# Sharing the gating multiply of the fourth layer's edge sweep between VectorE and ScalarE

A Trainium2 kernel in raw Bass, reviewed for correctness before it was run.

## The reference

~~~python
import numpy as np
import jax
import jax.numpy as jnp
def _softmax(x, axis=-1):
    return jax.nn.softmax(x, axis=axis)
def _gelu(x):
    return jax.nn.gelu(x, approximate=True)
def _silu(x):
    return jax.nn.silu(x)
def _sigmoid(x):
    return jax.nn.sigmoid(x)
def _layernorm(x, axis=-1, eps=1e-05):
    m = jnp.mean(x, axis=axis, keepdims=True)
    v = jnp.var(x, axis=axis, keepdims=True)
    return (x - m) / jnp.sqrt(v + eps)
def _scatter_add(tgt, idx, src, axis=0):
    return tgt.at[idx].add(src)
def _segment_sum(src, seg, n):
    return jax.ops.segment_sum(src, seg, n)
kernel_name = 'mk_gnn_resnorm_d4_gnn_r8_49c298'
def setup_inputs(seed: int=0):
    np.random.seed(seed)
    _w = jnp.asarray
    def _rec_inputs():
        import jax
        import jax.numpy as jnp
        _gk = jax.random.key(seed)
        x = -0.0005121 + 1.001 * jax.random.normal(jax.random.fold_in(_gk, 1), (12500, 32), jnp.float32)
        _s = jax.random.randint(jax.random.fold_in(_gk, 2), (200000,), 0, 12500, jnp.int32)
        _d = jax.random.randint(jax.random.fold_in(_gk, 3), (200000,), 0, 12500, jnp.int32)
        _loop = jnp.arange(12500, dtype=jnp.int32)
        src = jnp.concatenate([_s, _d, _loop])
        dst = jnp.concatenate([_d, _s, _loop])
        _o = jnp.argsort(dst, stable=True)
        src = src[_o]
        dst = dst[_o]
        edge_attr_32 = -8.16379e-05 + 0.999858 * jax.random.normal(jax.random.fold_in(_gk, 12), (412500, 32), jnp.float32)
        edge_weight = jax.random.uniform(jax.random.fold_in(_gk, 14), (412500,), jnp.float32, 0.0, 1)
        return (x, src, dst, edge_attr_32, edge_weight)
    x, src, dst, edge_attr_32, edge_weight = _rec_inputs()
    def _L0_gnn_setup():
        import jax, jax.numpy as jnp
        import numpy as np
        N_NODES = 12500
        N_EDGES = 200000
        D_FEAT = 32
        key = jax.random.key(seed)
        k1, k2, k3 = jax.random.split(key, 3)
        features = jax.random.normal(k1, (N_NODES, D_FEAT), dtype=jnp.float32)
        src = jax.random.randint(k2, (N_EDGES,), 0, N_NODES, dtype=jnp.int64)
        dst = jax.random.randint(k3, (N_EDGES,), 0, N_NODES, dtype=jnp.int64)
        return {'features': features, 'src': src, 'dst': dst}
    _L0_gnn_all = _L0_gnn_setup()
    _L0_gnn_in = {k: v for k, v in _L0_gnn_all.items() if k in ()}
    del _L0_gnn_all
    def _L1_gnn_setup():
        import jax, jax.numpy as jnp
        import numpy as np
        N_NODES = 12500
        N_EDGES = 400000
        D = 32
        N_LAYERS = 5
        def _gine_layer(x, edge_attr, src, dst, eps_l, W1_l, b1_l, W2_l, b2_l, n_nodes):
            msg = jax.nn.relu(x[src] + edge_attr)
            agg = jax.ops.segment_sum(msg, dst, num_segments=n_nodes)
            h = (1.0 + eps_l) * x + agg
            h = jax.nn.relu(h @ W1_l.T + b1_l)
            return h @ W2_l.T + b2_l
        key = jax.random.key(seed)
        ks = jax.random.split(key, 8)
        x = jax.random.normal(ks[0], (N_NODES, D), dtype=jnp.float32)
        edge_attr = jax.random.normal(ks[1], (N_EDGES, D), dtype=jnp.float32)
        edge_index = jax.random.randint(ks[2], (2, N_EDGES), 0, N_NODES, dtype=jnp.int64)
        eps = jnp.zeros((N_LAYERS,), dtype=jnp.float32)
        scale = 1.0 / np.sqrt(D)
        W1 = jax.random.normal(ks[3], (N_LAYERS, D, D), dtype=jnp.float32) * scale
        b1 = jax.random.normal(ks[4], (N_LAYERS, D), dtype=jnp.float32) * scale
        W2 = jax.random.normal(ks[5], (N_LAYERS, D, D), dtype=jnp.float32) * scale
        b2 = jax.random.normal(ks[6], (N_LAYERS, D), dtype=jnp.float32) * scale
        return {'x': x, 'edge_attr': edge_attr, 'eps': eps, 'W1': W1, 'b1': b1, 'W2': W2, 'b2': b2, 'edge_index': edge_index}
    _L1_gnn_all = _L1_gnn_setup()
    _L1_gnn_in = {k: v for k, v in _L1_gnn_all.items() if k in ('eps', 'W1', 'b1', 'W2', 'b2')}
    del _L1_gnn_all
    def _L2_gnn_setup():
        import jax, jax.numpy as jnp
        import numpy as np
        N_NODES = 12500
        N_EDGES = 200000
        F_IN = 32
        F_OUT = 32
        key = jax.random.key(seed)
        kx, kr, kc, kv, kw = jax.random.split(key, 5)
        x = jax.random.normal(kx, (N_NODES, F_IN), dtype=jnp.float32)
        rows = jnp.sort(jax.random.randint(kr, (N_EDGES,), 0, N_NODES, dtype=jnp.int64))
        cols = jax.random.randint(kc, (N_EDGES,), 0, N_NODES, dtype=jnp.int64)
        vals = jax.random.uniform(kv, (N_EDGES,), dtype=jnp.float32)
        weight = jax.random.normal(kw, (F_IN, F_OUT), dtype=jnp.float32) / np.sqrt(F_IN)
        return {'x': x, 'rows': rows, 'cols': cols, 'vals': vals, 'weight': weight}
    _L2_gnn_all = _L2_gnn_setup()
    _L2_gnn_in = {k: v for k, v in _L2_gnn_all.items() if k in ('weight',)}
    del _L2_gnn_all
    def _L3_gnn_setup():
        import jax, jax.numpy as jnp
        import numpy as np
        N_NODES = 12500
        N_EDGES = 250000
        C = 32
        key = jax.random.key(seed)
        k1, k2, k3, k4 = jax.random.split(key, 4)
        x = jax.random.normal(k1, (N_NODES, C), dtype=jnp.float32)
        edge_index = jax.random.randint(k2, (2, N_EDGES), 0, N_NODES, dtype=jnp.int64)
        initrange = 0.1
        w_src = jax.random.uniform(k3, (C,), dtype=jnp.float32, minval=-initrange, maxval=initrange)
        w_tgt = jax.random.uniform(k4, (C,), dtype=jnp.float32, minval=-initrange, maxval=initrange)
        gate_bias = jnp.zeros((1,), dtype=jnp.float32)
        return {'x': x, 'edge_index': edge_index, 'w_src': w_src, 'w_tgt': w_tgt, 'gate_bias': gate_bias}
    _L3_gnn_all = _L3_gnn_setup()
    _L3_gnn_in = {k: v for k, v in _L3_gnn_all.items() if k in ('w_src', 'w_tgt', 'gate_bias')}
    del _L3_gnn_all
    return {'x': x, 'src': src, 'dst': dst, 'edge_attr_32': edge_attr_32, 'edge_weight': edge_weight, 'L1_gnn_eps': _L1_gnn_in['eps'], 'L1_gnn_W1': _L1_gnn_in['W1'], 'L1_gnn_b1': _L1_gnn_in['b1'], 'L1_gnn_W2': _L1_gnn_in['W2'], 'L1_gnn_b2': _L1_gnn_in['b2'], 'L2_gnn_weight': _L2_gnn_in['weight'], 'L3_gnn_w_src': _L3_gnn_in['w_src'], 'L3_gnn_w_tgt': _L3_gnn_in['w_tgt'], 'L3_gnn_gate_bias': _L3_gnn_in['gate_bias']}
def reference(x, src, dst, edge_attr_32, edge_weight, L1_gnn_eps, L1_gnn_W1, L1_gnn_b1, L1_gnn_W2, L1_gnn_b2, L2_gnn_weight, L3_gnn_w_src, L3_gnn_w_tgt, L3_gnn_gate_bias):
    import jax
    import jax.numpy as jnp
    def _L0_gnn_ref(features, src, dst):
        import jax, jax.numpy as jnp
        import numpy as np
        N_NODES = 12500
        N_EDGES = 200000
        D_FEAT = 32
        messages = features[src]
        h = jax.ops.segment_sum(messages, dst, num_segments=N_NODES)
        return h
    def _L1_gnn_ref(x, edge_attr, eps, W1, b1, W2, b2, edge_index):
        import jax, jax.numpy as jnp
        import numpy as np
        N_NODES = 12500
        N_EDGES = 400000
        D = 32
        N_LAYERS = 5
        def _gine_layer(x, edge_attr, src, dst, eps_l, W1_l, b1_l, W2_l, b2_l, n_nodes):
            msg = jax.nn.relu(x[src] + edge_attr)
            agg = jax.ops.segment_sum(msg, dst, num_segments=n_nodes)
            h = (1.0 + eps_l) * x + agg
            h = jax.nn.relu(h @ W1_l.T + b1_l)
            return h @ W2_l.T + b2_l
        src = edge_index[0]
        dst = edge_index[1]
        n_nodes = x.shape[0]
        out = x
        for l in range(N_LAYERS):
            out = jax.nn.relu(_gine_layer(x, edge_attr, src, dst, eps[l], W1[l], b1[l], W2[l], b2[l], n_nodes))
        return out
    def _L2_gnn_ref(x, rows, cols, vals, weight):
        import jax, jax.numpy as jnp
        import numpy as np
        N_NODES = 12500
        N_EDGES = 200000
        F_IN = 32
        F_OUT = 32
        gathered = x[cols] * vals[:, None]
        z = jax.ops.segment_sum(gathered, rows, num_segments=x.shape[0])
        return z @ weight
    def _L3_gnn_ref(x, edge_index, w_src, w_tgt, gate_bias):
        import jax, jax.numpy as jnp
        import numpy as np
        N_NODES = 12500
        N_EDGES = 250000
        C = 32
        N = x.shape[0]
        src = edge_index[0]
        dst = edge_index[1]
        ones = jnp.ones(src.shape[0], dtype=x.dtype)
        deg = jax.ops.segment_sum(ones, src, num_segments=N)
        deg_inv_sqrt = jnp.where(deg > 0, deg ** (-0.5), 0.0)
        norm = deg_inv_sqrt[src] * deg_inv_sqrt[dst]
        x_j = x[src]
        x_i = x[dst]
        gate = jax.nn.sigmoid(x_j @ w_src + x_i @ w_tgt + gate_bias[0])
        msg = (norm * gate)[:, None] * x_j
        out = jax.ops.segment_sum(msg, dst, num_segments=N)
        return out
    edge_index = jnp.stack([src, dst])
    x = _layernorm(x + _L0_gnn_ref(x, src, dst), axis=-1)
    x = _layernorm(x + _L1_gnn_ref(x, edge_attr_32, L1_gnn_eps, L1_gnn_W1, L1_gnn_b1, L1_gnn_W2, L1_gnn_b2, edge_index), axis=-1)
    x = _layernorm(x + _L2_gnn_ref(x, src, dst, edge_weight, L2_gnn_weight), axis=-1)
    x = _layernorm(x + _L3_gnn_ref(x, edge_index, L3_gnn_w_src, L3_gnn_w_tgt, L3_gnn_gate_bias), axis=-1)
    return x
_drawn_inputs = setup_inputs
def setup_inputs(seed=0):
    import zlib
    import numpy as np
    out = dict(_drawn_inputs(seed))
    spreads = {'L1_gnn_eps': (0.0, 0.8)}
    factors = {'L1_gnn_b1': 8.0, 'L1_gnn_b2': 2.786, 'L3_gnn_w_src': 8.0, 'L3_gnn_w_tgt': 8.0}
    for name, (base, spread) in spreads.items():
        noise = np.random.default_rng([zlib.crc32(name.encode()), seed]).standard_normal(out[name].shape)
        drawn = base * np.exp(spread * noise) if base else spread * noise
        out[name] = jnp.asarray(drawn.astype(out[name].dtype))
    for name, factor in factors.items():
        out[name] = (out[name] * factor).astype(out[name].dtype)
    return out
~~~

## The kernel before

This version passed the check below.

Parts that the change does not touch are left out, as marked.

~~~python
from contextlib import ExitStack
import concourse.bass as bass
from concourse import mybir
F32 = mybir.dt.float32
BF16 = mybir.dt.bfloat16
F8 = mybir.dt.float8e4
I32 = mybir.dt.int32
I16 = mybir.dt.int16
ALU = mybir.AluOpType
ACT = mybir.ActivationFunctionType
X = mybir.AxisListType.X
P = 128
D = 32
G = 62
EC = P * G
HB = 98
NP = HB * P
BG = 14
BPC = HB // BG
SBG = 10
SBPC = -(-HB // SBG)
ROWS = P * HB
WIDE = 3 * 32 + 1
REC = D + 1
WIN = 256
YA = D + 1
BANK = 512
EPS = 1e-5
TILE = 125
QUAD = 4
FILLS = 16
LANES = 8
SPANS = ((0, 16), (16, 32), (32, 48), (48, 62))
BATCH = 8
WHOLE = (P - 1) // 16 * 16
RING = 4
FOUND = 5
HALF = SBG // 2
LEAD = 3
class Chunk:
    def __init__(self, turn, slot):
        self.turn, self.slot = turn, slot
        self.number = 2 * turn + slot
class Block:
    layout = (BPC, BG)
    def __init__(self, turn, place):
        self.turn, self.place = turn, place
        self.per_chunk, self.n = self.layout
        self.per_turn = 2 * self.per_chunk
        self.number = self.per_turn * turn + place
        self.chunk = 2 * turn + place // self.per_chunk
        self.par = place // self.per_chunk
        self.b = place % self.per_chunk
        self.slot = place % 2
        self.third = self.number % 3
        self.fourth = place % RING
        self.h0 = self.n * self.b
        self.n = min(self.n, HB - self.h0)
        self.hs = slice(self.h0, self.h0 + self.n)
        self.across = slice(self.h0 * P, (self.h0 + self.n) * P)
    def ahead(self, k):
        past, place = divmod(self.place + k, self.per_turn)
        return type(self)(self.turn + past, place)
class PassBlock(Block):
    def __init__(self, b, chunk, count):
        self.b, self.chunk, self.count = b, chunk, count
        self.number = count * b + chunk
        self.h0 = BG * b
class SourceBlock(Block):
    layout = (SBPC, SBG)
def build_program(nc, x, src, dst, edge_attr, edge_weight, eps, w1, b1, w2, b2, w_lin, w_src, w_tgt,
                  gate_bias, out):
    N = x.shape[0]
    E = src.shape[0]
    L = eps.shape[0]
    NCH = -(-E // EC)
    TURNS = NCH // 2
    BLOCKS = NCH * BPC
    SBLOCKS = NCH * SBPC
    FULL = (NCH - 1) * EC
    LAST_P = (E - FULL) // G
    LAST_G = (E - FULL) % G
    NT = NP + 2 * P
    QUADS = E // (QUAD * TILE)
    TILES = QUAD * QUADS
    REST = N - (P - 1) * HB
    assert NCH % 2 == 0 and x.shape[1] == D and 0 < REST <= HB
    assert 96 <= LAST_P < P - 1 and LAST_G > 0 and E % (QUAD * TILE) == 0
    slot_dram = [nc.dram_tensor(f"slot_table{c}", (ROWS + EC, REC), F32, kind="Internal").ap() for c in range(NCH)]
    row_dram = nc.dram_tensor("row_table", (NCH, 2, HB, P), BF16, kind="Internal").ap()
    near_dram = nc.dram_tensor("source_marks", (NCH, P, HB * P // 2), BF16, kind="Internal").ap()
    far_dram = nc.dram_tensor("target_marks", (NCH, BPC, P, BG * P), BF16, kind="Internal").ap()
    w_dram = nc.dram_tensor("slot_weight", (NCH, P, HB), F32, kind="Internal").ap()
    x2p_dram = nc.dram_tensor("x2_parts", (NT, 3 * D), BF16, kind="Internal").ap()
    bp_dram = nc.dram_tensor("target_parts", (NT, 4), BF16, kind="Internal").ap()
    t_dram = nc.dram_tensor("node_table", (NT, D), F32, kind="Internal").ap()
    y_dram = nc.dram_tensor("gated_table", (NT, D + 2), F32, kind="Internal").ap()
    z_dram = nc.dram_tensor("sum_table", (NT, REC), F32, kind="Internal").ap()
    with ExitStack() as ctx:
        def sb(name, shape, dt=F32, scope=ctx):
            return scope.enter_context(nc.sbuf_tensor(name, shape, dt))
        def sem(name):
            return ctx.enter_context(nc.semaphore(name))
        banks = ctx.enter_context(nc.psum_tensor("banks", [P, 8, BANK], F32))
# ... lines 105 to 209 left out
        hot_s = [hot_d3[:, r % 2, :, r // 2 * P:r // 2 * P + P, :] for r in range(4)]
        msg3 = sb("msg3", [P, 4, BG, 3 * D + 1], F32, late)
        top3 = msg3[:, :, :, :].rearrange("p s g q -> p (s g q)").bitcast(BF16).rearrange(
            "p (s g q t) -> p s g q t", s=4, g=BG, t=2)[:, :, :, :, 1]
        logit = sb("logit", [P, 2, BG], F32, late)
        gate = sb("gate", [P, 2, BG], F32, late)
        x_win = sb("x_win", [P, RING, 2, 3 * D], BF16, late)
        b_win = sb("b_win", [P, 2, 2, 4], BF16, late)
# ... lines 218 to 220 left out
        class NodeRoom:
            def __init__(self, big, small):
# ... lines 223 to 234 left out
                self.b1_col = words[:, 9 * P:9 * P + 1]
                self.scale = words[:, 9 * P + 1:9 * P + 2]
                self.bias = words[:, 9 * P + 2:9 * P + 3]
                self.a = words[:, 10 * P:10 * P + HB]
# ... lines 239 to 274 left out
                                                         sem("x_in"), sem("cleared"))
        lows_made, lows_turned, base_made, base_spread = (
            sem("lows_made"), sem("lows_turned"), sem("base_made"), sem("base_spread"))
        hot_h_made, grouped, group_copied, prefixed, prefix_copied = (
            sem("hot_h_made"), sem("grouped"), sem("group_copied"), sem("prefixed"), sem("prefix_copied"))
        ranked, moved_made, moved_done, lodl_made, rows_turned, rows_copied = (
            sem("ranked"), sem("moved_made"), sem("moved_done"), sem("lodl_made"), sem("rows_turned"),
            sem("rows_copied"))
        rows_out = [sem(f"rows_out{s}") for s in (0, 1)]
        recs_in = [sem(f"recs_in{s}") for s in (0, 1)]
        slots_zeroed = [sem(f"slots_zeroed{s}") for s in (0, 1)]
        scattered = [sem(f"scattered{k}") for k in range(LANES)]
        staged, spent = sem("staged"), sem("spent")
        worst_made, worst_summed, flagged = sem("worst_made"), sem("worst_summed"), sem("flagged")
        hot_t_made = [sem(f"hot_t_made{q}") for q in range(4)]
        hot_d_made = [sem(f"hot_d_made{q}") for q in range(4)]
        gathered = [sem(f"gathered{q}") for q in range(4)]
        taken = [sem(f"taken{q}") for q in range(4)]
        first_made = sem("first_made")
        rest_made = {q: sem(f"rest_made{q}") for q in (1, 2, 3)}
        msg_made = {q: sem(f"msg_made{q}") for q in (1, 2, 3)}
        summed = [sem(f"summed{q}") for q in range(4)]
        added = {q: sem(f"added{q}") for q in (0, 1, 3)}
        near_kept, near_out = sem("near_kept"), [sem(f"near_out{s}") for s in (0, 1)]
        far_kept, far_out = sem("far_kept"), [sem(f"far_out{s}") for s in (0, 1)]
        lo_in = [sem(f"lo_in{r}") for r in range(SBPC)]
        rec_back = [sem(f"rec_back{r}") for r in range(BPC)]
        dl_in = [sem(f"dl_in{r}") for r in range(BPC)]
        w_copied, w_out = sem("w_copied"), [sem(f"w_out{s}") for s in (0, 1)]
        chunk_in = [[sem(f"chunk_in{q}_{s}") for s in (0, 1)] for q in range(2)]
        logits_made, gated = sem("logits_made"), sem("gated")
        nodes_zeroed, sums_cleared = sem("nodes_zeroed"), sem("sums_cleared")
        win_in = chunk_in[0] + [sem(f"win_in{r}") for r in range(2, RING)]
        weights_in, pass_kept = sem("weights_in"), hot_t_made[3]
        turned = {q: sem(f"turned{q}") for q in (0, 1, 3)}
        params_cleared = {q: sem(f"params_cleared{q}") for q in (1, 2)}
        params_in = {q: sem(f"params_in{q}") for q in (1, 2)}
        tabled = sem("tabled")
        inner_made = {q: sem(f"inner_made{q}") for q in (1, 2)}
        inner_turned = {q: sem(f"inner_turned{q}") for q in (1, 2)}
        inner_copied = {q: sem(f"inner_copied{q}") for q in (1, 2)}
        hidden, rectified = sem("hidden"), sem("rectified")
        projected = {q: sem(f"projected{q}") for q in (1, 2)}
        evacuated = {q: sem(f"evacuated{q}") for q in (1, 2)}
        centred = [sem(f"centred{q}") for q in range(4)]
        rooted = [sem(f"rooted{q}") for q in range(4)]
        ready = [sem(f"ready{q}") for q in range(4)]
        stored = [sem(f"stored{q}") for q in range(4)]
        deg_made, deg_rooted = sem("deg_made"), sem("deg_rooted")
        ends_in, extra_in = lo_in[0:4], lo_in[4]
        rows_got = [[hot_t_made[j] for j in range(QUAD)], [hot_d_made[j] for j in range(QUAD)]]
        ends_got = rec_back[0:QUAD]
        tile_out = [dl_in[0:QUAD], [taken[j] for j in range(QUAD)]]
        keys_made, keys_turned = lo_in[5:7]
        same_made, tile_sum, totals_made = rec_back[4:7]
        tiles_done, z_zeroed, z_back = dl_in[4:7]
        gate_in, gate_out = chunk_in[0]
        quads_done = chunk_in[1][0]
        gen_ready = w_copied
        before_used, parts_made, passed = sem("before_used"), sem("parts_made"), sem("passed")
        def tables_zeroed(j):
# ... lines 336 to 344 left out
        def chunks(eng, first=0):
# ... lines 346 to 348 left out
            for slot in (0, 1):
                yield Chunk(TURNS - 1, slot), slot == 1
        def sweep(eng):
            with eng.Fori(0, TURNS - 1) as i:
                for place in range(14):
# ... lines 354 to 356 left out
        def source_sweep(eng):
# ... lines 358 to 360 left out
            for place in range(2 * SBPC):
                yield SourceBlock(TURNS - 1, place), 2 * SBPC - 1 - place
        def straight():
            for n in range(BLOCKS):
                yield Block(n // 14, n % 14), BLOCKS - 1 - n
# ... lines 366 to 388 left out
        def _(sp):
# ... lines 390 to 396 left out
            def zero_slots(number, zeroed):
                sp.dma_start(slot_dram[number][0:ROWS, :].rearrange(
                    "(p r) q -> p (r q)", p=P).rearrange("p (a w) -> p a w", a=BG),
                    zeros[:, :].unsqueeze(1).to_broadcast([P, BG, BG * REC // 2])
                ).then_inc(zeroed, 16)
            def zero_batch(j):
# ... lines 403 to 455 left out
            def load_params(layer):
                room = rooms[layer]
                if layer == 1:
                    sp.wait_ge(params_cleared[1], 2)
                    for q in range(4):
# ... lines 461 to 463 left out
                        sp.dma_start(room.b1_col[d, :], b1[last_layer, :].rearrange("(n a) -> n a", a=1)
                                     ).then_inc(params_in[1], 16)
                    sp.dma_start(room.b2_all, b2[last_layer:last_layer + 1, :].to_broadcast([P, D])
                                 ).then_inc(params_in[1], 16)
                    sp.dma_start(room.scale, row(eps)[:, last_layer:last_layer + 1].to_broadcast([P, 1])
                                 ).then_inc(params_in[1], 16)
                if layer == 2:
                    sp.wait_ge(params_cleared[2], 1)
                    for q in range(4):
                        d = slice(q * D, (q + 1) * D)
                        sp.dma_start(room.wt[d, 0, d], w_lin).then_inc(params_in[2], 16)
                    sp.dma_start(room.vec_src, row(w_src).to_broadcast([P, D])).then_inc(params_in[2], 16)
                    sp.dma_start(room.vec_tgt, row(w_tgt).to_broadcast([P, D])).then_inc(params_in[2], 16)
                    sp.dma_start(room.bias, row(gate_bias).to_broadcast([P, 1])).then_inc(params_in[2], 16)
            def store_out():
                sp.wait_ge(ready[3], 1)
# ... lines 480 to 485 left out
            def load_dl(blk):
                sp.dma_start(dl_bc[:, room_of(blk)],
                             row_dram[blk.chunk:blk.chunk + 1, 1, blk.h0:blk.h0 + BG, :]
                             .rearrange("c h r -> c (h r)").to_broadcast([P, BG * P])
                             ).then_inc(dl_in[blk.number % BPC], 16)
            def load_near(blk):
# ... lines 492 to 568 left out
            def general():
                for layer in range(4):
                    sp.dma_start(z_dram.rearrange("(p a) q -> p a q", p=P),
                                 zeros[:, 0:REC].unsqueeze(1).to_broadcast([P, NT // P, REC])).then_inc(z_zeroed, 16)
                    load_tiles(layer)
                    sp.wait_ge(tiles_done, layer + 1)
# ... lines 575 to 689 left out
        def _(dve):
# ... lines 691 to 801 left out
            def nodes(layer, sums, fast):
# ... lines 803 to 856 left out
                dve.drain()
                v.tensor_tensor(room.tmp, xs[:, :, :], xs[:, :, :], ALU.mult)
                dve.drain()
                v.tensor_reduce(stat[:, :], room.tmp, X, ALU.add).then_inc(centred[layer], 1)
                dve.wait_ge(rooted[layer], 1)
                v.reciprocal(stat[:, :], stat[:, :])
                dve.drain()
                v.tensor_tensor(xs[:, :, :], xs[:, :, :], across(stat[:, :]), ALU.mult)
                dve.drain()
                if layer < 2 and fast:
# ... lines 867 to 871 left out
                if layer == 2:
                    dve.wait_ge(params_in[2], 16 * 7)
                    v.tensor_tensor(room.tmp, xs[:, :, :], along(room.vec_src), ALU.mult)
                    dve.drain()
                    v.tensor_reduce(room.a, room.tmp, X, ALU.add)
                    dve.drain()
                    v.tensor_tensor(room.tmp, xs[:, :, :], along(room.vec_tgt), ALU.mult)
                    v.tensor_tensor(room.hs, xs[:, :, :], across(dis[:, :]), ALU.mult)
                    dve.drain()
                    v.tensor_reduce(room.b, room.tmp, X, ALU.add)
# ... lines 882 to 892 left out
            def make_hot_d(q, blk, hot):
                if q != 1:
                    dve.wait_ge(summed[q], blk.number + 1)
                half = blk.n // 2
                ids = lodl[:, bass.ds(blk.chunk, 1), HB + blk.h0:HB + blk.h0 + blk.n].rearrange(
                    "p c (a t) -> p (c a) t", t=2)
                steps = iota_d[:, :, :] if q == 3 else far_d
                v.tensor_tensor(hot[:, 0:half], ids.unsqueeze(2).to_broadcast([P, half, WIN, 2]),
                                steps.unsqueeze(1).to_broadcast([P, half, WIN, 2]), ALU.is_equal
                                ).then_inc(hot_d_made[q], 1)
            def make_hot_t(q, blk):
# ... lines 904 to 907 left out
                v.tensor_tensor(by_two(hot_t0[blk.fourth][:, 0:blk.n * P]), by_two(lo_bc[:, blk.across]),
                                far_p.to_broadcast([P, blk.n * P // 2, 2]), ALU.is_equal).then_inc(hot_t_made[q], 1)
            def make_hot_td(blk):
                dve.wait_ge(dl_in[blk.number % BPC], 16 * (blk.number // BPC) + 16)
# ... lines 912 to 917 left out
            def add_sums(q, table, before_chunk, par, seen):
                dve.wait_ge(summed[q], seen)
                base = window_base(dve, before_chunk)
                dve.drain()
# ... lines 922 to 926 left out
            def sum_sources():
                start_sweep(0)
                v.tensor_copy(part_two[:, :], part_col[:, 1:2].to_broadcast([P, 2]))
                dve.drain()
                v.tensor_copy(banks[:, 5, 0:WIN], words_of(iota_d))
# ... lines 932 to 947 left out
            def sum_edges():
# ... lines 949 to 952 left out
                def take(blk):
                    dve.wait_ge(gathered[1], blk.number + 3)
                    dve.wait_ge(rec_back[blk.b], 16 * blk.chunk + 16)
                    if blk.number >= RING:
                        dve.wait_ge(summed[1], blk.number - RING + 3)
                    v.tensor_tensor(msg1[blk.number % RING][:, :, 0:D],
                                    banks[:, blk.number % FOUND, 0:BG * D].rearrange("p (g f) -> p g f", f=D),
                                    rec_in[:, blk.b, :, 0:D], ALU.add).then_inc(taken[1], 1)
                first = Block(0, 0)
                take(first)
                for blk, more in straight():
                    make_hot_d(1, blk, hot_d1[blk.number % RING])
                    whole, upper = msg1[blk.number % RING], top1[blk.number % RING]
# ... lines 966 to 977 left out
            def sum_targets():
                v.memset(msg3[:, :, :, D], 1.0)
                dve.sem_inc(taken[2], RING - 1)
                dve.wait_ge(weights_in, 16)
                def take(blk):
                    dve.wait_ge(gathered[2], blk.number + 3)
                    if blk.number >= RING:
                        dve.wait_ge(summed[2], blk.number - RING + 3)
                    v.tensor_tensor(msg3[:, blk.number % RING, :, 0:D], banks[:, blk.number % 2, 0:BG * D].rearrange(
                        "p (g f) -> p g f", f=D),
                        w_all[:, blk.chunk, blk.h0:blk.h0 + BG].unsqueeze(2).to_broadcast([P, BG, D]),
                        ALU.mult).then_inc(taken[2], 1)
                def subtract_first(blk):
                    r = blk.number % RING
                    dve.wait_ge(taken[2], blk.number + RING)
                    v.tensor_tensor(msg3[:, r, :, D + 1:2 * D + 1], msg3[:, r, :, 0:D], top3[:, r, :, 0:D],
                                    ALU.subtract).then_inc(rest_made[2], 1)
                def make_hot_s(blk):
                    if blk.number >= RING:
                        dve.wait_ge(summed[2], blk.number - RING + 3)
                    ids = lodl[:, blk.chunk, blk.h0:blk.h0 + BG].rearrange("p (a t) -> p a t", t=2)
                    v.tensor_tensor(hot_s[blk.number % RING], ids.unsqueeze(2).to_broadcast([P, BG // 2, P, 2]),
                                    iota_d[:, 0:P, :].unsqueeze(1).to_broadcast([P, BG // 2, P, 2]), ALU.is_equal
                                    ).then_inc(hot_d_made[2], 1)
                def keep_pass(b):
                    dve.wait_ge(summed[2], NCH * (b + 1) + 2)
                    sums = [(slice(BG * b + 5 * j, min(BG * b + 5 * j + 5, BG * b + BG)),
                             banks[:, 2 + 3 * (b % 2) + j, 0:min(5, BG - 5 * j) * WIDE].rearrange(
# ... lines 1006 to 1017 left out
                make_hot_td(nth(2))
                subtract_first(nth(0))
                for blk, more in by_pass():
                    if more >= 1:
                        take(nth(blk.number + 1))
                    if more >= 3:
                        make_hot_td(nth(blk.number + 3))
                    if more >= 1:
                        subtract_first(nth(blk.number + 1))
                    make_hot_s(blk)
                    if blk.b and blk.chunk == 3:
                        keep_pass(blk.b - 1)
                keep_pass(BPC - 1)
                dve.drain()
                v.tensor_copy(rooms[2].hs, target_sums[:, :, 0:D])
                v.tensor_copy(deg[:, :], target_sums[:, :, D])
                dve.drain()
            def sum_gated():
                start_sweep(3)
                dve.wait_ge(sums_cleared, 1)
                def found(blk):
                    return banks[:, blk.third, 0:BG * 36].rearrange("p (g f) -> p g f", f=36)
                def make_logits(blk):
                    dve.wait_ge(gathered[3], blk.number + 3)
                    v.tensor_reduce(logit[:, blk.slot, :], found(blk)[:, :, D:36], X, ALU.add
                                    ).then_inc(logits_made, 1)
                def take(blk):
                    dve.wait_ge(gated, blk.number + 1)
                    if blk.number >= 3:
                        dve.wait_ge(summed[3], blk.number)
                    v.tensor_tensor(msg3[:, blk.third, :, 0:D], found(blk)[:, :, 0:D],
                                    gate[:, blk.slot, :].unsqueeze(2).to_broadcast([P, BG, D]), ALU.mult
                                    ).then_inc(taken[3], 1)
                def subtract_first(blk):
                    dve.wait_ge(taken[3], blk.number + 1)
                    v.tensor_tensor(msg3[:, blk.third, :, D:2 * D], msg3[:, blk.third, :, 0:D],
                                    top3[:, blk.third, :, 0:D], ALU.subtract).then_inc(rest_made[3], 1)
                first = Block(0, 0)
                make_logits(first)
                take(first)
                make_logits(first.ahead(1))
                subtract_first(first)
                for blk, more in straight():
                    if more >= 1:
                        take(blk.ahead(1))
                    make_hot_d(3, blk, hot_d3[:, blk.slot])
                    if more >= 1:
                        subtract_first(blk.ahead(1))
                    if more >= 2:
                        make_logits(blk.ahead(2))
                    if blk.b == 1:
                        add_sums(3, agg3, blk.chunk, 1 - blk.par, blk.number + 1)
                add_sums(3, agg3, NCH, 1, BLOCKS + 2)
                dve.drain().then_inc(added[3], 1)
            def fast():
                dve.wait_ge(moved_done, NCH + 1)
                for slot in (0, 1):
                    dve.wait_ge(rows_out[slot], 16 * (TURNS + 1))
                dve.wait_ge(x_in, 32)
                v.tensor_copy(room01.hs, xs[:, :, :])
                v.memset(agg[:, :], 0.0)
                dve.drain()
                split(lambda q: parts[:, :, q, :], room01.hs)
                dve.drain().then_inc(parts_made, 1)
                sum_sources()
                nodes(0, grid, True)
# ... lines 1084 to 1089 left out
            def general():
# ... lines 1091 to 1097 left out
                for layer in range(4):
                    half, past = layer // 2, 16 * QUADS * (layer % 2)
                    key = 0 if layer == 2 else 1
                    with dve.Fori(0, QUADS) as t:
                        for j in range(QUAD):
# ... lines 1103 to 1108 left out
                            dve.drain()
                            v.tensor_scalar(gen.wide, ones[0:TILE, 0:TILE], gen.key, None, ALU.mult)
                            dve.drain().then_inc(keys_made, 1)
                            dve.wait_ge(keys_turned, number + 1)
                            v.tensor_scalar(gen.same, banks[0:TILE, 0, 0:TILE], gen.key, None, ALU.is_equal)
                            dve.drain()
                            v.tensor_tensor(gen.wide, gen.same, gen.lower, ALU.mult)
                            v.tensor_tensor(gen.moved, gen.dump, gen.key, ALU.subtract)
                            dve.drain()
                            v.tensor_reduce(gen.count, gen.wide, X, ALU.max)
                            dve.drain()
                            v.tensor_tensor(gen.moved, gen.moved, gen.count, ALU.mult)
                            dve.drain()
                            dve.wait_ge(rows_got[half][j], 16 * t + (past + 16))
# ... lines 1123 to 1129 left out
                            if layer == 2:
                                v.tensor_scalar(gen.msg[:, 0:D], gen.got[:, 0:D], gen.weight[:, j:j + 1], None,
                                                ALU.mult)
                            if layer == 3:
                                dve.wait_ge(ends_got[j], 16 * t + 16)
                                v.tensor_tensor(gen.logit, gen.got[:, D:D + 1], gen.got2[:, D + 1:D + 2], ALU.add)
                                dve.drain().then_inc(gate_in, 1)
                                dve.wait_ge(gate_out, QUAD * t + (j + 1))
                                v.tensor_scalar(gen.msg[:, 0:D], gen.got[:, 0:D], gen.logit, None, ALU.mult)
                            dve.drain().then_inc(same_made, 1)
                            dve.wait_ge(tile_sum, number + 1)
# ... lines 1141 to 1147 left out
        def _(act):
# ... lines 1149 to 1196 left out
            def root(layer):
                act.wait_ge(centred[layer], 1)
                s.activation(stat[:, :], stat[:, :], ACT.Sqrt, bias=eps_col[:, :], scale=1.0 / D
                             ).then_inc(rooted[layer], 1)
            def nodes(layer):
# ... lines 1202 to 1225 left out
            def load_lo(blk):
                act.dma_start(lo_bc[:, blk.across],
                              row_dram[bass.ds(blk.chunk, 1), 0, blk.hs, :]
                              .rearrange("c h r -> c (h r)").to_broadcast([P, blk.n * P])
                              ).then_inc(lo_in[blk.b], 16)
            def load_rec(blk):
# ... lines 1232 to 1235 left out
            def sum_sources():
# ... lines 1237 to 1248 left out
                for blk, more in source_sweep(act):
                    act.wait_ge(gathered[0], blk.number + RING + 1)
                    act.wait_ge(summed[0], blk.number + 1)
                    for j, n in ((0, HALF), (1, blk.n - HALF)):
                        s.copy(msg0[blk.fourth][:, HALF * j:HALF * j + n, :],
# ... lines 1254 to 1261 left out
            def sum_edges():
# ... lines 1263 to 1275 left out
                    if blk.b == 0:
                        wait_scattered(act, blk.chunk + 1)
                    load_rec(blk)
                    act.dma_start(near1[:, halves(blk)], near_dram[blk.chunk, :, halves(blk)]
                                  ).then_inc(lo_in[blk.b], 16)
                first = Block(0, 0)
                for k in range(LEAD):
                    load(first.ahead(k))
                for blk, more in straight():
                    make_first(blk)
                    if more >= LEAD:
                        load(blk.ahead(LEAD))
                    keep_weight(blk)
                for slot in (0, 1):
                    act.wait_ge(w_out[slot], 16 * (TURNS + 1))
            def sum_targets():
                def keep_far(blk):
                    n = blk.number
                    act.wait_ge(hot_t_made[2], 2 * n + 2)
                    act.wait_ge(far_out[n % 2], 16 * (n // 2) + 16)
                    s.copy(far_now[:, n % 2, :].bitcast(F8), hot_td[:, n % RING].rearrange("p k m -> p (k m)"),
                           saturate=False).then_inc(far_kept, 2)
                for blk, more in by_pass():
                    keep_far(blk)
                for slot in (0, 1):
                    act.wait_ge(far_out[slot], 16 + 16 * (BLOCKS // 2))
            def sum_gated():
                def make_gate(blk):
                    act.wait_ge(logits_made, blk.number + 1)
                    s.activation(gate[:, blk.slot, :], logit[:, blk.slot, :], ACT.Sigmoid).then_inc(gated, 1)
                for blk, more in sweep(act):
                    make_gate(blk)
            def fast():
                act.wait_ge(parts_made, 1)
                sum_sources()
                root(0)
                act.wait_ge(ready[0], 1)
                sum_edges()
                nodes(1)
                act.wait_ge(ready[1], 1)
                sum_targets()
                nodes(2)
                act.wait_ge(ready[2], 1)
                sum_gated()
                root(3)
            def general():
                for layer in range(4):
                    if layer == 3:
                        with act.Fori(0, TILES) as t:
                            act.wait_ge(gate_in, t + 1)
                            s.activation(gen.logit, gen.logit, ACT.Sigmoid).then_inc(gate_out, 1)
                    nodes(layer)
            fast_or_general(act, fast, general)
        @block.tensor
        def _(pe):
            t = nc.tensor
            pe.sem_inc(moved_done, 1)
            pe.sem_inc(gathered[0], RING)
            for q in (1, 2, 3):
                pe.sem_inc(gathered[q], 2)
            pe.wait_ge(numbered, 9)
            pe.wait_ge(lows_made, 1)
            t.transpose(banks[0:NCH, 6, 0:P], low[:, :], ident[:, :])
# ... lines 1339 to 1432 left out
            def start_sums(q):
                t.matmul(banks[0:3 * D, 7, 0:WIN], null[0:1, 0:3 * D], null[0:1, 0:WIN], start=True, stop=True
                         ).then_inc(summed[q], RING if q == 0 else 2)
            def slots_of(blk, g):
                return slice(g * P, (g + 1) * P)
            def kept_of(blk, g):
                return slice((blk.h0 + g) * P, (blk.h0 + g + 1) * P)
            def sum_block(q, blk, rows, hot):
# ... lines 1441 to 1443 left out
                for g in range(blk.n):
                    mm = t.matmul(banks[0:3 * D, 6 + blk.par, 0:WIN], rows[:, g, :], hot[:, g // 2, :, g % 2], start=(blk.b == 0 and g == 0),
                                  stop=(blk.b == blk.per_chunk - 1 and g == blk.n - 1))
                mm.then_inc(summed[q], 1)
            def sum_sources():
                def gather(blk, taken_before):
# ... lines 1450 to 1466 left out
            def sum_edges():
# ... lines 1468 to 1476 left out
                for k in range(FOUND):
                    gather(first.ahead(k))
                for blk, more in straight():
                    if more >= FOUND:
                        pe.wait_ge(taken[1], blk.number + 1)
# ... lines 1482 to 1484 left out
            def sum_targets():
# ... lines 1486 to 1495 left out
                def scatter(n, r, bank):
                    pe.wait_ge(hot_d_made[2], n + 1)
                    pe.wait_ge(msg_made[2], n + 1)
                    for g in range(BG):
                        at = WIDE * (g % 5)
                        mm = t.matmul(banks[:, bank + g // 5, at:at + WIDE], hot_s[r][:, g // 2, :, g % 2],
                                      top3[:, r, g, 0:WIDE], start=False, stop=False, skip_group_check=True)
                    mm.then_inc(summed[2], 1)
                def start_pass(b):
                    if b >= 2:
# ... lines 1506 to 1511 left out
                    if b == 0:
                        mm.then_inc(summed[2], 2)
                turns = NCH // RING
                def one_turn(b, i, last):
# ... lines 1516 to 1519 left out
                            pe.wait_ge(taken[2], n + RING)
                            gather(n + 2, turns * b + i + past, ahead)
                        scatter(n, r, 2 + 3 * (b % 2))
                gather(0, 0, 0)
                gather(1, 1 // RING, 1)
                for b in range(BPC):
                    start_pass(b)
                    with pe.Fori(0, turns - b // (BPC - 1)) as i:
                        one_turn(b, i, False)
                one_turn(BPC - 1, turns - 1, True)
            def sum_gated():
                def gather(blk):
                    pe.wait_ge(lo_in[blk.b], 16 * blk.chunk + (16 + 32 * NCH))
                    pe.wait_ge(chunk_in[1][blk.par], 16 * blk.turn + 16)
                    wait_alone(pe, dl_in[blk.b], 16 * blk.chunk + (16 + 16 * NCH))
                    for g in range(BG):
                        at = 36 * g
                        for q in range(3):
                            t.matmul(banks[:, blk.third, at:at + YA], near8[:, kept_of(blk, g)],
                                     parts3[:, blk.h0 + g, q, :], start=(q == 0), stop=(q == 2))
                        for k in (0, 1):
                            mm = t.matmul(banks[:, blk.third, at + YA:at + 36], hot_far[:, blk.b, k, slots_of(blk, g)],
                                          b_win[:, blk.par, k, 0:3], start=(k == 0), stop=(k == 1))
                    mm.then_inc(gathered[3], 1)
                first = Block(0, 0)
                for k in range(3):
                    gather(first.ahead(k))
                for blk, more in straight():
                    if more >= 3:
                        pe.wait_ge(taken[3], blk.number + 1)
                        gather(blk.ahead(3))
                    pe.wait_ge(msg_made[3], blk.number + 1)
                    sum_block(3, blk, top3[:, blk.third, :, 0:3 * D], hot_d3[:, blk.slot])
            def fast():
                pe.wait_ge(parts_made, 1)
                start_sums(0)
                sum_sources()
                turn_sums(0, agg)
                pe.wait_ge(ready[0], 1)
                start_sums(1)
                sum_edges()
                turn_sums(1, agg)
                nodes(1)
                pe.wait_ge(ready[1], 1)
                sum_targets()
                nodes(2)
                pe.wait_ge(ready[2], 1)
                start_sums(3)
                sum_gated()
                turn_sums(3, agg3)
            def general():
                for layer in range(4):
                    with pe.Fori(0, TILES) as i:
                        number = i + TILES * layer
                        pe.wait_ge(keys_made, number + 1)
                        t.matmul(banks[0:TILE, 0, 0:TILE], gen.wide, ident[0:TILE, 0:TILE], start=True, stop=True
                                 ).then_inc(keys_turned, 1)
                        pe.wait_ge(same_made, number + 1)
                        t.matmul(banks[0:TILE, 1, 0:REC], gen.same, gen.msg, start=True, stop=True
                                 ).then_inc(tile_sum, 1)
                    if layer in (1, 2):
                        nodes(layer)
            fast_or_general(pe, fast, general)
_INS = ["x", "src", "dst", "edge_attr_32", "edge_weight", "L1_gnn_eps", "L1_gnn_W1", "L1_gnn_b1",
        "L1_gnn_W2", "L1_gnn_b2", "L2_gnn_weight", "L3_gnn_w_src", "L3_gnn_w_tgt", "L3_gnn_gate_bias"]
def kernel(**inputs):
# ... lines 1586 to 1590 left out
    for name in _INS:
        a = np.ascontiguousarray(inputs[name])
        arrays[name] = a
        args.append(nc.dram_tensor(name, a.shape, mybir.dt.from_np(a.dtype), kind="ExternalInput").ap())
    n, d = inputs["x"].shape
    args.append(nc.dram_tensor("out", (n, d), F32, kind="ExternalOutput").ap())
# ... lines 1597 to 1600 left out
~~~

## The change

In the gated layer VectorE multiplied each block's gathered source rows by their sigmoid gates, alongside its marks, logits and subtraction. ScalarE only ran one small sigmoid per block. The change gives the first `SHARE` = 6 of the 14 edge groups to ScalarE as scaled copies from PSUM into `msg3`, and leaves VectorE the other 8. A new semaphore `shared` tells VectorE's subtraction and TensorE's next gather that ScalarE's part is done, and ScalarE's loop is unrolled so that `blk.third` is a constant.

~~~diff
--- before.py
+++ after.py
@@ -34,8 +34,9 @@
 BATCH = 8
 WHOLE = (P - 1) // 16 * 16
 RING = 4
 FOUND = 5
+SHARE = 6
 HALF = SBG // 2
 LEAD = 3
 class Chunk:
     def __init__(self, turn, slot):
@@ -301,9 +302,9 @@
         rec_back = [sem(f"rec_back{r}") for r in range(BPC)]
         dl_in = [sem(f"dl_in{r}") for r in range(BPC)]
         w_copied, w_out = sem("w_copied"), [sem(f"w_out{s}") for s in (0, 1)]
         chunk_in = [[sem(f"chunk_in{q}_{s}") for s in (0, 1)] for q in range(2)]
-        logits_made, gated = sem("logits_made"), sem("gated")
+        logits_made, gated, shared = sem("logits_made"), sem("gated"), sem("shared")
         nodes_zeroed, sums_cleared = sem("nodes_zeroed"), sem("sums_cleared")
         win_in = chunk_in[0] + [sem(f"win_in{r}") for r in range(2, RING)]
         weights_in, pass_kept = sem("weights_in"), hot_t_made[3]
         turned = {q: sem(f"turned{q}") for q in (0, 1, 3)}
@@ -1044,13 +1045,14 @@
                 def take(blk):
                     dve.wait_ge(gated, blk.number + 1)
                     if blk.number >= 3:
                         dve.wait_ge(summed[3], blk.number)
-                    v.tensor_tensor(msg3[:, blk.third, :, 0:D], found(blk)[:, :, 0:D],
-                                    gate[:, blk.slot, :].unsqueeze(2).to_broadcast([P, BG, D]), ALU.mult
+                    v.tensor_tensor(msg3[:, blk.third, SHARE:BG, 0:D], found(blk)[:, SHARE:BG, 0:D],
+                                    gate[:, blk.slot, SHARE:BG].unsqueeze(2).to_broadcast([P, BG - SHARE, D]), ALU.mult
                                     ).then_inc(taken[3], 1)
                 def subtract_first(blk):
                     dve.wait_ge(taken[3], blk.number + 1)
+                    dve.wait_ge(shared, SHARE * blk.number + SHARE)
                     v.tensor_tensor(msg3[:, blk.third, :, D:2 * D], msg3[:, blk.third, :, 0:D],
                                     top3[:, blk.third, :, 0:D], ALU.subtract).then_inc(rest_made[3], 1)
                 first = Block(0, 0)
                 make_logits(first)
@@ -1302,10 +1304,18 @@
             def sum_gated():
                 def make_gate(blk):
                     act.wait_ge(logits_made, blk.number + 1)
                     s.activation(gate[:, blk.slot, :], logit[:, blk.slot, :], ACT.Sigmoid).then_inc(gated, 1)
-                for blk, more in sweep(act):
+                def take_share(blk):
+                    act.wait_ge(gated, blk.number + 1)
+                    if blk.number >= 3:
+                        act.wait_ge(summed[3], blk.number)
+                    for g in range(SHARE):
+                        s.activation(msg3[:, blk.third, g, 0:D], banks[:, blk.third, 36 * g:36 * g + D], ACT.Copy,
+                                     scale=gate[:, blk.slot, g:g + 1]).then_inc(shared, 1)
+                for blk, more in straight():
                     make_gate(blk)
+                    take_share(blk)
             def fast():
                 act.wait_ge(parts_made, 1)
                 sum_sources()
                 root(0)
@@ -1546,8 +1556,9 @@
                     gather(first.ahead(k))
                 for blk, more in straight():
                     if more >= 3:
                         pe.wait_ge(taken[3], blk.number + 1)
+                        pe.wait_ge(shared, SHARE * blk.number + SHARE)
                         gather(blk.ahead(3))
                     pe.wait_ge(msg_made[3], blk.number + 1)
                     sum_block(3, blk, top3[:, blk.third, :, 0:3 * D], hot_d3[:, blk.slot])
             def fast():
~~~

## The check

The check is the build for the chip, then a run in the instruction-level simulator with its race detector on. The run must end, and the outputs must be finite and agree with the reference within bounds. The ways it can end:

A. it passes
B. a data race: two accesses to the same memory (SBUF, PSUM or DRAM) that nothing orders, a PSUM bank conflict among them
C. a semaphore race: a wait that different increments can meet, or an increment or clear that is not ordered with a wait and can change what the wait sees
D. deadlock or hang: instructions wait on each other for ever, whether the build finds the cycle, the simulator stops, or the run times out
E. NaN or inf turns up in an output or on the way
F. wrong values: finite, but they differ from the reference by more than the check allows
G. a read of memory that was never written or still holds another tile's data, or an access out of bounds
H. the build refuses the kernel: no space, an operand or instruction that the hardware rules do not allow, or a check of the builder such as low-precision accumulation
I. the chip stops the program with an error

## The review, before the run

**PSUM banks 0 to 2 (`banks[:, blk.third, …]`).** TensorE's `gather` writes a bank. VectorE reads it in `make_logits` and `take`, and ScalarE now reads it in `take_share`.

- Write before read: `make_logits` waits on `gathered[3]`. ScalarE's `make_gate` waits on `logits_made`, so its PSUM reads follow the gather.
- Read before overwrite: `gather(blk.ahead(3))` waits on `taken[3]` at n+1 and on `shared` at 6n+6. Both readers have finished by then.
- Reader against reader: `take(n)` on VectorE starts at `dve.wait_ge(gated, blk.number + 1)`. `take_share(n)` on ScalarE starts at `act.wait_ge(gated, blk.number + 1)`. The same increment releases both, and neither waits for the other.

For block 0, VectorE streams columns 216 to 247 and so on up to 499 of bank 0 while ScalarE reads columns 0 to 31, 36 to 67 and so on of the same bank, on all 128 partitions. The columns are disjoint, but a bank has 512 fp32 columns and all 14 × 36 = 504 lie in one. The Trainium skill's PSUM page counts two engines on one bank and quadrant at once as a collision, reads against reads and disjoint columns included. No semaphore separates the pair, and the two start together in each of the 364 blocks. In the code shown, the earlier version had only VectorE reading these banks here, so the exposure is new. The open question is whether the detector counts two reads.

**`msg3`.** ScalarE writes groups 0 to 5 and VectorE groups 6 to 13, columns 0 to 31, so the writes are disjoint. Slot reuse waits on `summed[3]` ≥ n. `start_sums(3)` gives 2 and each block 1, so n means `sum_block(n-3)` has finished. `subtract_first` waits on both `taken[3]` and `shared` before it reads all 14 groups. `rest_made[3]`, and the `msg_made[3]` that TensorE waits on, come after it. For the first three blocks ScalarE has passed `act.wait_ge(ready[2], 1)`. Safe.

**`gate`.** ScalarE waits on its own `gated` before it reads the scale column. `make_gate(n)` overwrites the slot of n-2. It needs `make_logits(n)`, which VectorE issues after `subtract_first(n-1)` has waited for `shared` ≥ 6n and `taken[3]` ≥ n. Both readers of n-2 are done. Safe.

**`logit`.** `make_logits(n)` follows `take(n-1)`, which waited for `gated` ≥ n. Safe.

**Counts of `shared`.** There are six increments per block, all from ScalarE in queue order, and both waits ask for 6n+6. 412500 edges over 7936 give NCH = 52 and BLOCKS = 364, so the last value is 2184. `lo_in` already goes higher. No other engine increments it.

**Progress.** VectorE's trip m needs `gated` ≥ m+2, hence `take_share(m)` on ScalarE. That needs `sum_block(m-3)`, which needs only earlier blocks. `take_share(m+1)` needs `sum_block(m-2)`, which waits for `take_share(m-2)`. TensorE's new wait in trip n asks for block n's share, which does not depend on `gather(n+3)`. There is no cycle.

**Operands.** The ScalarE output and input are [128, 32] fp32, with a [128, 1] fp32 scale. The slices 36g to 36g+31 match `found`'s layout. `Copy` is in every table set, so there is no table switch. About 150 semaphores are visible, and one more should fit, though part of the list is hidden.

**Numerics.** The product is still fp32 times fp32, with a zero bias.

**Unrolling.** `straight()` gives integer block numbers, and 364 × 7 activations is comparable to other unrolled phases.

Least trust goes to the concurrent VectorE and ScalarE reads of bank `blk.third`. Every other ordering closes on a line of code; this one does not.

Chances: A 0.33, B 0.56, C 0.02, D 0.02, E 0.01, F 0.01, G 0.01, H 0.03, I 0.01.

Forecast: B.

## The result

The version failed with a data race.

~~~text
PsumBankConflict: PSUM bank conflict (core 0): Activation READ(banks) and the earlier DVE READ(banks) both use PSUM bank 0, partitions 0-31, and nothing orders them: the earlier instruction is DVE instruction #5536 and engine Activation is only synchronized with DVE instructions through #5535. Two engines may not access one 2048-byte PSUM bank within the same 32-partition quadrant at the same time, reads included and whether or not their bytes overlap (here partitions 0-127 on DVE and 0-127 on Activation): the bank is one single-ported RAM per partition and the hardware does not arbitrate. On trn2 the NEFF runs to completion and NRT reports TRAINIUM_NC_ERROR_TYPE_PSUM_COLLISION (NRT_EXEC_COMPLETED_WITH_ERR, code 1004), a colliding read can return corrupted data and a colliding Activation or DVE write is mostly dropped; measured for every pairing of a PE write, an Activation read or write and a DVE read or write in one block, clean across quadrants and across banks. Order the two with a semaphore wait, or put them on different banks. (neuron-cc's scheduler fences such pairs, in a pass concourse does not run; Tile serializes the accesses to each PSUM bank.)
Prior Instruction I-30596 : DVE TensorTensor wait:S[gated]>=1 out=[dt.float32@msg3_set+582:[[5432, 128], [97, 8], [1, 32]]] in=[dt.float32@banks_set+216:[[4096, 128], [36, 8], [1, 32]], dt.float32@gate_set+6:[[28, 128], [1, 8], [0, 32]]] op=AluOpType.mult  update:S[taken3]++1
Current Instruction I-40487 : ACT Activation wait:S[gated]>=1 out=[dt.float32@msg3_set:[[5432, 128], [1, 32]]] in=[dt.float32@banks_set:[[4096, 128], [1, 32]], 0, dt.float32@gate_set:[[28, 128], [1, 1]], 0] func=ActivationFunctionType.Copy  update:S[shared]++1
~~~

## The repair

A later version passed the same check. Against the failing version:

~~~diff
--- before.py
+++ after.py
@@ -29,19 +29,18 @@
 TILE = 125
 QUAD = 4
 FILLS = 16
 LANES = 8
 SPANS = ((0, 16), (16, 32), (32, 48), (48, 62))
 BATCH = 8
 WHOLE = (P - 1) // 16 * 16
 RING = 4
 FOUND = 5
-SHARE = 6
 HALF = SBG // 2
 LEAD = 3
 class Chunk:
     def __init__(self, turn, slot):
         self.turn, self.slot = turn, slot
         self.number = 2 * turn + slot
 class Block:
     layout = (BPC, BG)
     def __init__(self, turn, place):
@@ -297,19 +296,19 @@
         summed = [sem(f"summed{q}") for q in range(4)]
         added = {q: sem(f"added{q}") for q in (0, 1, 3)}
         near_kept, near_out = sem("near_kept"), [sem(f"near_out{s}") for s in (0, 1)]
         far_kept, far_out = sem("far_kept"), [sem(f"far_out{s}") for s in (0, 1)]
         lo_in = [sem(f"lo_in{r}") for r in range(SBPC)]
         rec_back = [sem(f"rec_back{r}") for r in range(BPC)]
         dl_in = [sem(f"dl_in{r}") for r in range(BPC)]
         w_copied, w_out = sem("w_copied"), [sem(f"w_out{s}") for s in (0, 1)]
         chunk_in = [[sem(f"chunk_in{q}_{s}") for s in (0, 1)] for q in range(2)]
-        logits_made, gated, shared = sem("logits_made"), sem("gated"), sem("shared")
+        logits_made, gated = sem("logits_made"), sem("gated")
         nodes_zeroed, sums_cleared = sem("nodes_zeroed"), sem("sums_cleared")
         win_in = chunk_in[0] + [sem(f"win_in{r}") for r in range(2, RING)]
         weights_in, pass_kept = sem("weights_in"), hot_t_made[3]
         turned = {q: sem(f"turned{q}") for q in (0, 1, 3)}
         params_cleared = {q: sem(f"params_cleared{q}") for q in (1, 2)}
         params_in = {q: sem(f"params_in{q}") for q in (1, 2)}
         tabled = sem("tabled")
         inner_made = {q: sem(f"inner_made{q}") for q in (1, 2)}
         inner_turned = {q: sem(f"inner_turned{q}") for q in (1, 2)}
@@ -1036,38 +1035,27 @@
             def sum_gated():
                 start_sweep(3)
                 dve.wait_ge(sums_cleared, 1)
                 def found(blk):
                     return banks[:, blk.third, 0:BG * 36].rearrange("p (g f) -> p g f", f=36)
                 def make_logits(blk):
                     dve.wait_ge(gathered[3], blk.number + 3)
                     v.tensor_reduce(logit[:, blk.slot, :], found(blk)[:, :, D:36], X, ALU.add
                                     ).then_inc(logits_made, 1)
-                def take(blk):
-                    dve.wait_ge(gated, blk.number + 1)
-                    if blk.number >= 3:
-                        dve.wait_ge(summed[3], blk.number)
-                    v.tensor_tensor(msg3[:, blk.third, SHARE:BG, 0:D], found(blk)[:, SHARE:BG, 0:D],
-                                    gate[:, blk.slot, SHARE:BG].unsqueeze(2).to_broadcast([P, BG - SHARE, D]), ALU.mult
-                                    ).then_inc(taken[3], 1)
                 def subtract_first(blk):
                     dve.wait_ge(taken[3], blk.number + 1)
-                    dve.wait_ge(shared, SHARE * blk.number + SHARE)
                     v.tensor_tensor(msg3[:, blk.third, :, D:2 * D], msg3[:, blk.third, :, 0:D],
                                     top3[:, blk.third, :, 0:D], ALU.subtract).then_inc(rest_made[3], 1)
                 first = Block(0, 0)
                 make_logits(first)
-                take(first)
                 make_logits(first.ahead(1))
                 subtract_first(first)
                 for blk, more in straight():
-                    if more >= 1:
-                        take(blk.ahead(1))
                     make_hot_d(3, blk, hot_d3[:, blk.slot])
                     if more >= 1:
                         subtract_first(blk.ahead(1))
                     if more >= 2:
                         make_logits(blk.ahead(2))
                     if blk.b == 1:
                         add_sums(3, agg3, blk.chunk, 1 - blk.par, blk.number + 1)
                 add_sums(3, agg3, NCH, 1, BLOCKS + 2)
                 dve.drain().then_inc(added[3], 1)
@@ -1299,28 +1287,29 @@
                            saturate=False).then_inc(far_kept, 2)
                 for blk, more in by_pass():
                     keep_far(blk)
                 for slot in (0, 1):
                     act.wait_ge(far_out[slot], 16 + 16 * (BLOCKS // 2))
             def sum_gated():
                 def make_gate(blk):
                     act.wait_ge(logits_made, blk.number + 1)
                     s.activation(gate[:, blk.slot, :], logit[:, blk.slot, :], ACT.Sigmoid).then_inc(gated, 1)
-                def take_share(blk):
+                def take(blk):
                     act.wait_ge(gated, blk.number + 1)
                     if blk.number >= 3:
                         act.wait_ge(summed[3], blk.number)
-                    for g in range(SHARE):
-                        s.activation(msg3[:, blk.third, g, 0:D], banks[:, blk.third, 36 * g:36 * g + D], ACT.Copy,
-                                     scale=gate[:, blk.slot, g:g + 1]).then_inc(shared, 1)
+                    for g in range(BG):
+                        mul = s.activation(msg3[:, blk.third, g, 0:D], banks[:, blk.third, 36 * g:36 * g + D], ACT.Copy,
+                                           scale=gate[:, blk.slot, g:g + 1])
+                    mul.then_inc(taken[3], 1)
                 for blk, more in straight():
                     make_gate(blk)
-                    take_share(blk)
+                    take(blk)
             def fast():
                 act.wait_ge(parts_made, 1)
                 sum_sources()
                 root(0)
                 act.wait_ge(ready[0], 1)
                 sum_edges()
                 nodes(1)
                 act.wait_ge(ready[1], 1)
                 sum_targets()
@@ -1551,19 +1540,18 @@
                             mm = t.matmul(banks[:, blk.third, at + YA:at + 36], hot_far[:, blk.b, k, slots_of(blk, g)],
                                           b_win[:, blk.par, k, 0:3], start=(k == 0), stop=(k == 1))
                     mm.then_inc(gathered[3], 1)
                 first = Block(0, 0)
                 for k in range(3):
                     gather(first.ahead(k))
                 for blk, more in straight():
                     if more >= 3:
                         pe.wait_ge(taken[3], blk.number + 1)
-                        pe.wait_ge(shared, SHARE * blk.number + SHARE)
                         gather(blk.ahead(3))
                     pe.wait_ge(msg_made[3], blk.number + 1)
                     sum_block(3, blk, top3[:, blk.third, :, 0:3 * D], hot_d3[:, blk.slot])
             def fast():
                 pe.wait_ge(parts_made, 1)
                 start_sums(0)
                 sum_sources()
                 turn_sums(0, agg)
                 pe.wait_ge(ready[0], 1)
~~~

## Which parts matter

Each of these was run through the same check:

- only the part of the repair at lines 1063 to 1064 (from `if more >= 1:`) of the failing version: failed with a data race, as before
- the repair without its part at lines 38 to 38 (from `SHARE = 6`) of the failing version: passed the check
- the repair without its part at lines 306 to 306 (from `logits_made, gated, shared = sem("logits_made"), sem("gated"), sem("sh`) of the failing version: passed the check

## Why

**The fault.** The change splits one block's multiply between two engines but leaves both halves reading one PSUM bank, with nothing between them.

- VectorE's `take` reads `found(blk)[:, SHARE:BG, 0:D]`, which lies in bank `blk.third`.
- ScalarE's `take_share` reads `banks[:, blk.third, 36 * g:36 * g + D]` in that same bank.
- A block fills 14 × 36 = 504 of the bank's 512 fp32 columns, so both shares are always in one bank, on all 128 partitions.

The tool's pair is block 0, as its operands and waits show.

- The DVE TensorTensor starts at `banks_set+216`. That is 6 × 36 columns into bank 0. Its gate operand is `gate_set+6`, and its wait is `S[gated]>=1`. This is `take(first)`.
- The Activation reads `banks_set` at offset 0 with the first gate column and also waits `S[gated]>=1`. This is `take_share` of block 0 with g = 0.

**Order of events.** VectorE runs `make_logits(first)`, which posts `logits_made`. ScalarE waits for that, runs `make_gate` and posts `gated`. That one increment lets both multiplies go.

ScalarE's last knowledge of VectorE is `logits_made`, posted before `take(first)` in VectorE's code. Hence the message says that ScalarE is synchronized with DVE instructions only through #5535. In the gated layer's code shown, `taken[3]` and `shared` are waited on only later, by `subtract_first` and by TensorE. They protect `msg3` and the next gather, not the two readers from each other.

**What removes it.** The repair takes the multiply off VectorE. The definition of `take` and both of its calls leave VectorE's `sum_gated`. ScalarE's `take` runs `for g in range(BG)` and posts `taken[3]` once, on its last activation.

In the code shown, VectorE then reads a gathered bank only in `make_logits(n)`, which precedes ScalarE's read through `logits_made` and `gated`. VectorE's next read of that bank is `make_logits(n+3)`. It waits for `gather(n+3)`, which waits for `taken[3]` ≥ n+1, now ScalarE's increment. The conflicting pair no longer exists, so this is a cure and does not merely silence the check.

**What the runs of parts decide.** Removing only the in-loop `take(blk.ahead(1))` still failed with a data race. `take(first)` remains in that version and still meets ScalarE's share of block 0, though the pair reported for that run is not printed.

Keeping `SHARE = 6` passed, and so did keeping the `shared` semaphore declaration. Both deletions are cleanup. The two `shared` waits had to go once nothing increments that semaphore, or VectorE and TensorE would wait for ever (not run).

**A smaller alternative.** Keep the split and put `act.wait_ge(taken[3], blk.number + 1)` before the loop over `SHARE` in `take_share`. VectorE's `take(n)` waits for `make_gate(n)`, which precedes that wait on ScalarE, and from block 3 on also for `sum_block(n-3)`, which needs only earlier shares, so no cycle shows in the code printed. The two shares of one block would then run one after the other (not run).

**Not settled.** The report is for block 0. Later blocks have the same missing order by the code, but no run shows them separately.

## On a chip

Yes, harm is likely: the Trainium skill's PSUM page reports that a ScalarE read and a VectorE read of one bank and quadrant, even at disjoint columns, raised `PSUM_COLLISION` on every execute measured with overlapping streams, and that colliding reads mostly return wrong data. Here one `gated` increment releases both readers of block 0, so overlap is probable, but no chip run of this kernel is shown.

## The review in hindsight

The review named the fault and the letter. The deciding step was to set the two readers' waits side by side: "The same increment releases both, and neither waits for the other." It then counted 504 columns to show that disjoint columns still share a bank, and chose block 0 as the example, which is the pair in the tool's message.

One sentence is too strong: "the two start together in each of the 364 blocks". For block 1, VectorE runs `subtract_first(first)` between `make_logits(first.ahead(1))` and the `take` of block 1. After a trip with `blk.b == 1`, `add_sums` comes before the next `take`. In those blocks ScalarE may well begin earlier. What holds in every block is that nothing orders the two, and that is enough for the check.

The 0.33 for passing rested on "whether the detector counts two reads". The review had already cited the rule that counts them, and the check lists PSUM bank conflicts among races.

## What to carry to other kernels

When a PSUM tile's work is split between ScalarE and VectorE, check order per bank and 32-partition quadrant, not per column: two reads of disjoint columns still conflict. Look at what releases each engine; waiting on the same increment does not by itself order two consumers. Waits that protect the output buffer and the next overwrite of the bank need not order its readers. Giving all the concurrent reads of a bank to one engine passed the check here.
